# Attention phase: value projection gathered into one PSUM bank, with its evacuation and semaphore counts rewritten to match

A Trainium2 kernel in raw Bass, reviewed for correctness before it was run.

## The reference

~~~python
import numpy as np
import jax
import jax.numpy as jnp
def _softmax(x, axis=-1):
    return jax.nn.softmax(x, axis=axis)
def _gelu(x):
    return jax.nn.gelu(x, approximate=True)
def _silu(x):
    return jax.nn.silu(x)
def _sigmoid(x):
    return jax.nn.sigmoid(x)
def _layernorm(x, axis=-1, eps=1e-05):
    m = jnp.mean(x, axis=axis, keepdims=True)
    v = jnp.var(x, axis=axis, keepdims=True)
    return (x - m) / jnp.sqrt(v + eps)
def _scatter_add(tgt, idx, src, axis=0):
    return tgt.at[idx].add(src)
def _segment_sum(src, seg, n):
    return jax.ops.segment_sum(src, seg, n)
kernel_name = 'mk_adaln_attn_ffn_d1_seqx_r8_91f478'
def setup_inputs(seed: int=0):
    np.random.seed(seed)
    _w = jnp.asarray
    def _rec_inputs():
        import jax
        import jax.numpy as jnp
        _rk = jax.random.key(seed)
        x = -0.000125 + 0.9999 * jax.random.normal(jax.random.fold_in(_rk, 1), (128, 32, 512), jnp.float32)
        _lenS = 32 - jax.random.randint(jax.random.fold_in(_rk, 7), (128,), 0, max(1, 32 // 4) + 1, jnp.int32)
        _lenS2 = 32 - jax.random.randint(jax.random.fold_in(_rk, 8), (128,), 0, max(1, 32 // 4) + 1, jnp.int32)
        cond_128 = 0.0061147 + 1.02565 * jax.random.normal(jax.random.fold_in(_rk, 11), (128, 128), jnp.float32)
        fside_S_0 = -0.022604 + 0.987366 * jax.random.normal(jax.random.fold_in(_rk, 12), (32,), jnp.float32)
        return (x, cond_128, fside_S_0)
    x, cond_128, fside_S_0 = _rec_inputs()
    def _L0_cond_setup():
        import jax, jax.numpy as jnp
        import numpy as np
        from jax import lax
        N, C_IN, L = (32, 32, 512)
        C_OUT, K, GROUPS = (32, 9, 4)
        C_DIM, PAD, STRIDE = (128, 4, 1)
        key = jax.random.key(seed)
        k1, k2, k3, k4, k5 = jax.random.split(key, 5)
        x = jax.random.normal(k1, (N, C_IN, L), dtype=jnp.float32)
        c = jax.random.normal(k2, (N, C_DIM), dtype=jnp.float32)
        weight = jax.random.normal(k3, (C_OUT, C_IN // GROUPS, K), dtype=jnp.float32)
        c_weight = jax.random.normal(k4, (C_OUT, C_DIM), dtype=jnp.float32)
        bias = jax.random.normal(k5, (C_OUT,), dtype=jnp.float32)
        return {'x': x, 'c': c, 'weight': weight, 'c_weight': c_weight, 'bias': bias}
    _L0_cond_all = _L0_cond_setup()
    _L0_cond_in = {k: v for k, v in _L0_cond_all.items() if k in ('weight', 'c_weight')}
    del _L0_cond_all
    def _L0_attn_setup():
        import jax, jax.numpy as jnp
        import numpy as np
        HIDDEN = 512
        NH = 32
        NKV = 8
        HD = 128
        GS = 128
        BASE = 10000.0
        B, S = (2, 256)
        def _dequant(codes, scales):
            w = codes.astype(jnp.float32) - 8.0
            return w * jnp.repeat(scales, GS, axis=0)
        def _rope(x):
            s, d = (x.shape[2], x.shape[3])
            pos = jnp.arange(s, dtype=jnp.float32)
            inv_freq = 1.0 / BASE ** (jnp.arange(0, d, 2, dtype=jnp.float32) / d)
            f = pos[:, None] * inv_freq[None, :]
            cos = jnp.cos(f)[None, None]
            sin = jnp.sin(f)[None, None]
            xe = x[..., ::2]
            xo = x[..., 1::2]
            re = xe * cos - xo * sin
            ro = xo * cos + xe * sin
            return jnp.stack([re, ro], axis=-1).reshape(x.shape)
        key = jax.random.key(seed)
        ks = jax.random.split(key, 9)
        def codes(k, i, o):
            return jax.random.randint(k, (i, o), 0, 16, dtype=jnp.int32)
        def scales(k, i, o):
            return jax.random.uniform(k, (i // GS, o), dtype=jnp.float32) * 0.02
        return {'hidden_states': jax.random.normal(ks[0], (B, S, HIDDEN), jnp.float32), 'q_codes': codes(ks[1], HIDDEN, NH * HD), 'q_scales': scales(ks[2], HIDDEN, NH * HD), 'k_codes': codes(ks[3], HIDDEN, NKV * HD), 'k_scales': scales(ks[4], HIDDEN, NKV * HD), 'v_codes': codes(ks[5], HIDDEN, NKV * HD), 'v_scales': scales(ks[6], HIDDEN, NKV * HD), 'o_codes': codes(ks[7], NH * HD, HIDDEN), 'o_scales': scales(ks[8], NH * HD, HIDDEN)}
    _L0_attn_all = _L0_attn_setup()
    _L0_attn_in = {k: v for k, v in _L0_attn_all.items() if k in ('q_codes', 'q_scales', 'k_codes', 'k_scales', 'v_codes', 'v_scales', 'o_codes', 'o_scales')}
    del _L0_attn_all
    def _L0_cond2_setup():
        import jax, jax.numpy as jnp
        import numpy as np
        K = 8
        T = 1.0
        D_EMBD = 128
        IN_C = 32
        OUT_C = 32
        BS = 32
        H = 512
        HID = 128
        key = jax.random.key(seed)
        ks = jax.random.split(key, 10)
        s = lambda fan_in: 1.0 / np.sqrt(fan_in)
        return {'x': jax.random.normal(ks[0], (BS, IN_C, H), dtype=jnp.float32), 'embedding': jax.random.normal(ks[1], (BS, D_EMBD), dtype=jnp.float32), 'W0': jax.random.normal(ks[2], (D_EMBD, HID), dtype=jnp.float32) * s(D_EMBD), 'b0': jnp.zeros((HID,), dtype=jnp.float32), 'W1': jax.random.normal(ks[3], (HID, HID), dtype=jnp.float32) * s(HID), 'b1': jnp.zeros((HID,), dtype=jnp.float32), 'W2': jax.random.normal(ks[4], (HID, K), dtype=jnp.float32) * s(HID), 'b2': jnp.zeros((K,), dtype=jnp.float32), 'weight': jax.random.normal(ks[5], (K, OUT_C, IN_C, 1), dtype=jnp.float32) * s(IN_C), 'bias_k': jax.random.normal(ks[6], (K, OUT_C), dtype=jnp.float32) * 0.1}
    _L0_cond2_all = _L0_cond2_setup()
    _L0_cond2_in = {k: v for k, v in _L0_cond2_all.items() if k in ('W0', 'b0', 'W1', 'b1', 'W2', 'b2', 'weight', 'bias_k')}
    del _L0_cond2_all
    def _L0_ffn_setup():
        import jax, jax.numpy as jnp
        import numpy as np
        N_EXPERTS = 28
        TOP_K = 2
        RANK = 8
        LORA_ALPHA = 16
        SCALING = LORA_ALPHA / RANK
        TEMP = 1.0
        key = jax.random.key(seed)
        ks = jax.random.split(key, 5)
        B, S, D_IN, D_OUT = (4, 256, 512, 512)
        x = jax.random.normal(ks[0], (B, S, D_IN), dtype=jnp.float32)
        base_W = jax.random.normal(ks[1], (D_OUT, D_IN), dtype=jnp.float32) * (1.0 / np.sqrt(D_IN))
        gate_W = jax.random.normal(ks[2], (N_EXPERTS, D_IN), dtype=jnp.float32) * (1.0 / np.sqrt(D_IN))
        lora_A = jax.random.normal(ks[3], (N_EXPERTS, RANK, D_IN), dtype=jnp.float32) * (1.0 / np.sqrt(D_IN))
        lora_B = jax.random.normal(ks[4], (N_EXPERTS, D_OUT, RANK), dtype=jnp.float32) * 0.01
        return {'x': x, 'base_W': base_W, 'gate_W': gate_W, 'lora_A': lora_A, 'lora_B': lora_B}
    _L0_ffn_all = _L0_ffn_setup()
    _L0_ffn_in = {k: v for k, v in _L0_ffn_all.items() if k in ('base_W', 'gate_W', 'lora_A', 'lora_B')}
    del _L0_ffn_all
    return {'x': x, 'cond_128': cond_128, 'fside_S_0': fside_S_0, 'L0_cond_weight': _L0_cond_in['weight'], 'L0_cond_c_weight': _L0_cond_in['c_weight'], 'L0_attn_q_codes': _L0_attn_in['q_codes'], 'L0_attn_q_scales': _L0_attn_in['q_scales'], 'L0_attn_k_codes': _L0_attn_in['k_codes'], 'L0_attn_k_scales': _L0_attn_in['k_scales'], 'L0_attn_v_codes': _L0_attn_in['v_codes'], 'L0_attn_v_scales': _L0_attn_in['v_scales'], 'L0_attn_o_codes': _L0_attn_in['o_codes'], 'L0_attn_o_scales': _L0_attn_in['o_scales'], 'L0_cond2_W0': _L0_cond2_in['W0'], 'L0_cond2_b0': _L0_cond2_in['b0'], 'L0_cond2_W1': _L0_cond2_in['W1'], 'L0_cond2_b1': _L0_cond2_in['b1'], 'L0_cond2_W2': _L0_cond2_in['W2'], 'L0_cond2_b2': _L0_cond2_in['b2'], 'L0_cond2_weight': _L0_cond2_in['weight'], 'L0_cond2_bias_k': _L0_cond2_in['bias_k'], 'L0_ffn_base_W': _L0_ffn_in['base_W'], 'L0_ffn_gate_W': _L0_ffn_in['gate_W'], 'L0_ffn_lora_A': _L0_ffn_in['lora_A'], 'L0_ffn_lora_B': _L0_ffn_in['lora_B']}
def reference(x, cond_128, fside_S_0, L0_cond_weight, L0_cond_c_weight, L0_attn_q_codes, L0_attn_q_scales, L0_attn_k_codes, L0_attn_k_scales, L0_attn_v_codes, L0_attn_v_scales, L0_attn_o_codes, L0_attn_o_scales, L0_cond2_W0, L0_cond2_b0, L0_cond2_W1, L0_cond2_b1, L0_cond2_W2, L0_cond2_b2, L0_cond2_weight, L0_cond2_bias_k, L0_ffn_base_W, L0_ffn_gate_W, L0_ffn_lora_A, L0_ffn_lora_B):
    import jax
    import jax.numpy as jnp
    def _L0_cond_ref(x, c, weight, c_weight, bias):
        import jax, jax.numpy as jnp
        import numpy as np
        from jax import lax
        N, C_IN, L = (32, 32, 512)
        C_OUT, K, GROUPS = (32, 9, 4)
        C_DIM, PAD, STRIDE = (128, 4, 1)
        out = lax.conv_general_dilated(x, weight, window_strides=(STRIDE,), padding=[(PAD, PAD)], dimension_numbers=('NCH', 'OIH', 'NCH'), feature_group_count=GROUPS)
        ctx = jnp.einsum('nd,od->no', c, c_weight)
        out = out + ctx[:, :, None] + bias[None, :, None]
        return out
    def _L0_attn_ref(hidden_states, q_codes, q_scales, k_codes, k_scales, v_codes, v_scales, o_codes, o_scales):
        import jax, jax.numpy as jnp
        import numpy as np
        HIDDEN = 512
        NH = 32
        NKV = 8
        HD = 128
        GS = 128
        BASE = 10000.0
        B, S = (2, 256)
        def _dequant(codes, scales):
            w = codes.astype(jnp.float32) - 8.0
            return w * jnp.repeat(scales, GS, axis=0)
        def _rope(x):
            s, d = (x.shape[2], x.shape[3])
            pos = jnp.arange(s, dtype=jnp.float32)
            inv_freq = 1.0 / BASE ** (jnp.arange(0, d, 2, dtype=jnp.float32) / d)
            f = pos[:, None] * inv_freq[None, :]
            cos = jnp.cos(f)[None, None]
            sin = jnp.sin(f)[None, None]
            xe = x[..., ::2]
            xo = x[..., 1::2]
            re = xe * cos - xo * sin
            ro = xo * cos + xe * sin
            return jnp.stack([re, ro], axis=-1).reshape(x.shape)
        b, s, _ = hidden_states.shape
        q = hidden_states @ _dequant(q_codes, q_scales)
        k = hidden_states @ _dequant(k_codes, k_scales)
        v = hidden_states @ _dequant(v_codes, v_scales)
        q = q.reshape(b, s, NH, HD).transpose(0, 2, 1, 3)
        k = k.reshape(b, s, NKV, HD).transpose(0, 2, 1, 3)
        v = v.reshape(b, s, NKV, HD).transpose(0, 2, 1, 3)
        q = _rope(q)
        k = _rope(k)
        rf = NH // NKV
        k = jnp.repeat(k, rf, axis=1)
        v = jnp.repeat(v, rf, axis=1)
        scale = HD ** (-0.5)
        causal = jnp.tril(jnp.ones((s, s), dtype=bool))
        mask = jnp.where(causal, 0.0, -jnp.inf).astype(q.dtype)
        scores = jnp.einsum('bhqd,bhkd->bhqk', q, k) * scale + mask[None, None]
        attn = jax.nn.softmax(scores, axis=-1)
        out = jnp.einsum('bhqk,bhkd->bhqd', attn, v)
        out = out.transpose(0, 2, 1, 3).reshape(b, s, NH * HD)
        return out @ _dequant(o_codes, o_scales)
    def _L0_cond2_ref(x, embedding, W0, b0, W1, b1, W2, b2, weight, bias_k):
        import jax, jax.numpy as jnp
        import numpy as np
        K = 8
        T = 1.0
        D_EMBD = 128
        IN_C = 32
        OUT_C = 32
        BS = 32
        H = 512
        HID = 128
        h = jax.nn.gelu(embedding @ W0 + b0, approximate=False)
        h = jax.nn.gelu(h @ W1 + b1, approximate=False)
        att = jax.nn.softmax((h @ W2 + b2) / T, axis=-1)
        agg_w = jnp.einsum('bk,koi->boi', att, weight[..., 0])
        agg_b = att @ bias_k
        out = jnp.einsum('boi,bih->boh', agg_w, x) + agg_b[:, :, None]
        return out
    def _L0_ffn_ref(x, base_W, gate_W, lora_A, lora_B):
        import jax, jax.numpy as jnp
        import numpy as np
        N_EXPERTS = 28
        TOP_K = 2
        RANK = 8
        LORA_ALPHA = 16
        SCALING = LORA_ALPHA / RANK
        TEMP = 1.0
        B, S, D_in = x.shape
        xf = x.reshape(B * S, D_in)
        base = xf @ base_W.T
        logits = xf @ gate_W.T
        top_vals, top_idx = jax.lax.top_k(logits, TOP_K)
        top_probs = jax.nn.softmax(top_vals / TEMP, axis=-1)
        N = xf.shape[0]
        gate_full = jnp.zeros((N, N_EXPERTS), dtype=xf.dtype).at[jnp.arange(N)[:, None], top_idx].add(top_probs)
        h = jnp.einsum('nd,erd->ner', xf, lora_A)
        h = h * (gate_full * SCALING)[:, :, None]
        lora_out = jnp.einsum('ner,eor->no', h, lora_B)
        out = base + lora_out
        return out.reshape(B, S, -1)
    x = x + _L0_attn_ref(_L0_cond_ref(x, cond_128, L0_cond_weight, L0_cond_c_weight, fside_S_0), L0_attn_q_codes, L0_attn_q_scales, L0_attn_k_codes, L0_attn_k_scales, L0_attn_v_codes, L0_attn_v_scales, L0_attn_o_codes, L0_attn_o_scales)
    x = x + _L0_ffn_ref(_L0_cond2_ref(x, cond_128, L0_cond2_W0, L0_cond2_b0, L0_cond2_W1, L0_cond2_b1, L0_cond2_W2, L0_cond2_b2, L0_cond2_weight, L0_cond2_bias_k), L0_ffn_base_W, L0_ffn_gate_W, L0_ffn_lora_A, L0_ffn_lora_B)
    return x
_drawn_inputs = setup_inputs
def setup_inputs(seed=0):
    import zlib
    import numpy as np
    out = dict(_drawn_inputs(seed))
    spreads = {'L0_cond2_b0': (0.0, 0.71), 'L0_cond2_b1': (0.0, 0.471), 'L0_cond2_b2': (0.0, 0.1)}
    factors = {'L0_cond2_bias_k': 8.0,
     'L0_ffn_gate_W': 2.774,
     'L0_ffn_lora_A': 3.071,
     'L0_ffn_lora_B': 2.719}
    for name, (base, spread) in spreads.items():
        noise = np.random.default_rng([zlib.crc32(name.encode()), seed]).standard_normal(out[name].shape)
        drawn = base * np.exp(spread * noise) if base else spread * noise
        out[name] = jnp.asarray(drawn.astype(out[name].dtype))
    for name, factor in factors.items():
        out[name] = (out[name] * factor).astype(out[name].dtype)
    return out
~~~

## The kernel before

This version passed the check below.

Parts that the change does not touch are left out, as marked.

~~~python
from contextlib import ExitStack
import concourse.bass as bass
from concourse import mybir
F32 = mybir.dt.float32
F16 = mybir.dt.float16
BF16 = mybir.dt.bfloat16
I32 = mybir.dt.int32
U32 = mybir.dt.uint32
ALU = mybir.AluOpType
ACT = mybir.ActivationFunctionType
AX = mybir.AxisListType
P = 128
B, S, D = 128, 32, 512
TOKENS = B * S
TILES = TOKENS // P
TB = P // S
KT = D // P
CHUNK = 512
CHUNKS = TOKENS // CHUNK
CT = CHUNK // P
NKV, RF, HD = 8, 4, 128
TAPS, PAD, CGROUPS = 9, 4, 4
CG = S // CGROUPS
XP = D + 2 * PAD
WQ = 2048
WK, WV, WO, WKVO = 0, 512, 1024, 3072
QSTEP = WQ * NKV // TILES
WSTEP = WKVO * NKV // TILES
STEPS_G = TILES // NKV
WSCALE = 256.0
FSCALE = 64.0
SM_SCALE = float(HD) ** -0.5
EXPERTS, RANK, LORA = 28, 8, 2.0
ER = EXPERTS * RANK
EH = ER // 2
GL = EXPERTS + ER
COND_K = 8
PASSES = ((0, 0), (0, 1), (1, 0))
def layer(nc, a, out):
    w_codes = nc.dram_tensor("w_codes", [P, NKV * WQ], F16, kind="Internal").ap()
    w_split = nc.dram_tensor("w_split", [P, 2, NKV * WKVO], F16, kind="Internal").ap()
    ctx_rows = nc.dram_tensor("ctx_rows", [B, S], F32, kind="Internal").ap()
    aggb_rows = nc.dram_tensor("aggb_rows", [B, S], F32, kind="Internal").ap()
    aggw_rows = nc.dram_tensor("aggw_rows", [B, S * S], F32, kind="Internal").ap()
    with ExitStack() as ctx:
        bank = [ctx.enter_context(nc.psum_tensor(f"bank{n}", [P, 512], F32)) for n in range(8)]
        x1 = ctx.enter_context(nc.sbuf_tensor("x1", [P, TILES, D], F32))
        h_ctx = ExitStack()
        hT = h_ctx.enter_context(nc.sbuf_tensor("hT", [P, KT, 2, TOKENS], F16))
        with ExitStack() as c1:
            conv_w = c1.enter_context(nc.sbuf_tensor("conv_w", [P, 2, TAPS, P], F16))
# ... lines 52 to 58 left out
def setup(nc, a, bank, conv_w, ctx_rows, aggb_rows, aggw_rows):
    with ExitStack() as c:
        def sb(name, shape, dt=F32):
            return c.enter_context(nc.sbuf_tensor(name, shape, dt))
        def sem(name):
            return c.enter_context(nc.semaphore(name))
# ... lines 65 to 120 left out
        def _(act):
# ... lines 122 to 127 left out
            act.wait_ge(conv_loaded, 16 * TB * CGROUPS)
            act.activation(conv_w[:, 0], conv_f[:], ACT.Copy).then_inc(conv_hi, 1)
            for n, bias in enumerate((b0, b1)):
                act.wait_ge(hid_psum, n + 1)
# ... lines 132 to 135 left out
        def _(pe):
            pe.wait_ge(params_loaded, 16 * 12)
            pe.matmul(bank[0][:, 0:S], cond_T[:], cw_T[:], start=True, stop=True).then_inc(ctx_psum, 1)
            pe.matmul(bank[1][:, 0:B], w0[:], cond_T[:], start=True, stop=True).then_inc(hid_psum, 1)
            pe.wait_ge(hid_done, 1)
            pe.matmul(bank[2][:, 0:B], w1[:], hid[:, 0], start=True, stop=True).then_inc(hid_psum, 1)
            pe.wait_ge(hid_done, 2)
            pe.matmul(bank[3][:, 0:COND_K], hid[:, 1], w2[:], start=True, stop=True).then_inc(att_psum, 1)
            pe.wait_ge(att_step, 5)
            pe.transpose(bank[4][0:COND_K, 0:B], att[:], ident[:]).then_inc(att_T_psum, 1)
            pe.wait_ge(att_T_done, 1)
            for n in range(2):
                pe.matmul(bank[5 + n][:, :], att_T[:], kern[:, 512 * n:512 * (n + 1)],
                          start=True, stop=True).then_inc(agg_psum, 1)
            pe.matmul(bank[7][:, 0:S], att_T[:], kern_b[:], start=True, stop=True).then_inc(agg_psum, 1)
        @block.vector
        def _(dve):
            dve.wait_ge(ctx_psum, 1)
            dve.tensor_tensor(ctx_sb[:], bank[0][:, 0:S], fside[:], ALU.add).then_inc(ctx_added, 1)
            dve.wait_ge(conv_hi, 1)
            dve.tensor_tensor(conv_w[:, 1], conv_f[:], conv_w[:, 0], ALU.subtract).then_inc(conv_lo, 1)
            dve.wait_ge(att_psum, 1)
            dve.tensor_tensor(att[:], bank[3][:, 0:COND_K], b2[:], ALU.add).then_inc(att_step, 1)
            dve.wait_ge(att_step, 1)
            dve.tensor_reduce(stat[:, 0:1], att[:], AX.X, ALU.max).then_inc(att_max, 1)
            dve.wait_ge(att_max, 1)
            dve.tensor_scalar(att[:], att[:], stat[:, 0:1], None, ALU.subtract).then_inc(att_step, 1)
            dve.wait_ge(att_exp, 1)
            dve.reduce_sum(stat[:, 1:2], att[:], AX.X).then_inc(att_step, 1)
            dve.wait_ge(att_step, 3)
            dve.reciprocal(stat[:, 2:3], stat[:, 1:2]).then_inc(att_step, 1)
            dve.wait_ge(att_step, 4)
            dve.tensor_scalar(att[:], att[:], stat[:, 2:3], None, ALU.mult).then_inc(att_step, 1)
            dve.wait_ge(att_T_psum, 1)
            dve.tensor_copy(att_T[:], bank[4][0:COND_K, 0:B]).then_inc(att_T_done, 1)
# ... lines 171 to 175 left out
def conv_and_dequant(nc, a, bank, x1, hT, conv_w, ctx_rows, w_codes, w_split):
    with ExitStack() as c:
        def sb(name, shape, dt=F32):
            return c.enter_context(nc.sbuf_tensor(name, shape, dt))
        def sem(name):
            return c.enter_context(nc.semaphore(name))
# ... lines 182 to 203 left out
        ROUNDS = TILES // 2
# ... lines 205 to 208 left out
        def _(sp):
            def load_x(r):
                sp.dma_start(x1[:, bass.ds(2 * r, 2)], x_rows[bass.ds(2 * r, 2)].rearrange("t p l -> p t l")).then_inc(x_loaded, 16)
            def load(t, n):
                sp.dma_start(codes[:, n], a["codes"][bass.ds(t, 1)].rearrange("t p n -> p (t n)")).then_inc(codes_loaded[n], 16)
                sp.dma_start(w_f[:, n], a["scales"][bass.ds(t, 1)].rearrange("t n -> (t n)")
                             .partition_broadcast(P)).then_inc(codes_loaded[n], 16)
            def store(t, n):
                sp.wait_ge(w_lo, t + 1)
                sp.dma_start(w_codes[:, bass.ds(t * QSTEP, QSTEP)], wq16[:, n]).then_inc(w_stored[n], 16)
                sp.dma_start(w_split[:, :, bass.ds(t * WSTEP, WSTEP)], w_hl[:, n]).then_inc(w_stored[n], 16)
            load_x(0)
            for n in range(2):
# ... lines 222 to 234 left out
        def _(act):
            def split_x(t, r, n):
                act.wait_ge(x_loaded, 16 * (r + 1))
                act.activation(x_hl[:, n, 0, PAD:PAD + D], x1[:, bass.ds(t, 1)].rearrange("p t l -> p (t l)"),
                               ACT.Copy).then_inc(x_hi, 1)
            def rest(t, r, n, first):
                act.wait_ge(w_dequant, t + 1)
                act.activation(w_hl[:, n, 0], w_f[:, n], ACT.Copy, scale=WSCALE).then_inc(w_hi, 1)
                act.wait_ge(h_added, t + 1)
                act.activation(hT[:, :, 0, bass.ds(t * P, P)], h_f[:, n], ACT.Copy).then_inc(h_hi, 1)
            act.wait_ge(pads_zeroed, 1)
            split_x(0, 0, 0)
# ... lines 247 to 257 left out
        def _(pool):
            def split_x(t, n):
                pool.wait_ge(x_hi, t + 1)
                pool.tensor_tensor(x_hl[:, n, 1, PAD:PAD + D], x1[:, bass.ds(t, 1)].rearrange("p t l -> p (t l)"),
                                   x_hl[:, n, 0, PAD:PAD + D], ALU.subtract).then_inc(x_lo, 1)
            def split_h(t, n):
                pool.wait_ge(h_hi, t + 1)
                pool.tensor_tensor(hT[:, :, 1, bass.ds(t * P, P)], h_f[:, n], hT[:, :, 0, bass.ds(t * P, P)],
                                   ALU.subtract).then_inc(h_lo, 1)
            pool.memset(x_hl[:], 0.0).then_inc(pads_zeroed, 1)
            for n in range(2):
# ... lines 269 to 276 left out
        def _(dve):
            def work(t, r, n, first):
# ... lines 279 to 281 left out
                dve.scalar_tensor_tensor(out=w_f[:, n], in0=codes[:, n, QSTEP:], scalar=-8.0, in1=w_f[:, n],
                                         op0=ALU.add, op1=ALU.mult).then_inc(w_dequant, 1)
                dve.tensor_scalar(wq16[:, n], codes[:, n, 0:QSTEP], -8.0, None, ALU.add)
                dve.wait_ge(w_hi, t + 1)
                dve.scalar_tensor_tensor(out=w_hl[:, n, 1], in0=w_f[:, n], scalar=WSCALE, in1=w_hl[:, n, 0],
                                         op0=ALU.mult, op1=ALU.subtract).then_inc(w_lo, 1)
                dve.wait_ge(conv_psum, t + 1)
                if not first:
                    dve.wait_ge(h_lo, t - 1)
                dve.tensor_tensor(h_f[:, n], bank[n][:].rearrange("p (k t) -> p k t", k=KT),
                                  ctx_bc[:, bass.ds(t * P, P)].unsqueeze(1).broadcast_to([P, KT, P]),
                                  ALU.add).then_inc(h_added, 1)
            dve.wait_ge(ctx_loaded, 16)
            for n in range(2):
# ... lines 296 to 300 left out
        def _(pe):
            def conv(t, n, first):
# ... lines 303 to 305 left out
                for k in range(KT):
                    for tap in range(TAPS):
                        for xp, wp in PASSES:
                            mm = pe.matmul(bank[n][:, k * P:(k + 1) * P], x_hl[:, n, xp, k * P + tap:k * P + tap + P],
                                           conv_w[:, wp, tap], start=tap == 0 and (xp, wp) == PASSES[0],
                                           stop=tap == TAPS - 1 and (xp, wp) == PASSES[-1])
                mm.then_inc(conv_psum, 1)
            for n in range(2):
                conv(n, n, True)
# ... lines 315 to 317 left out
def attention(nc, c, a, bank, x1, hT, w_codes, w_split):
    def sb(name, shape, dt=F32):
        return c.enter_context(nc.sbuf_tensor(name, shape, dt))
    def sem(name):
        return c.enter_context(nc.semaphore(name))
    STEPS = NKV * CHUNKS
# ... lines 324 to 353 left out
    wo_loaded = sem("wo_loaded")
    k_psum = sem("k_psum")
    q_psum = sem("q_psum")
    q_scaled = sem("q_scaled")
    q_summed = sem("q_summed")
    q_total = sem("q_total")
    v_psum = sem("v_psum")
    scores_psum = sem("scores_psum")
    pv_psum = sem("pv_psum")
    o_psum = sem("o_psum")
    k_products = sem("k_products")
    k_rotated = sem("k_rotated")
    k_hi = sem("k_hi")
    k_ready = sem("k_ready")
    q_products = sem("q_products")
    q_rotated = sem("q_rotated")
    q_hi = sem("q_hi")
    q_lo = sem("q_lo")
    q_moved = sem("q_moved")
    q_ready = sem("q_ready")
    v_hi = sem("v_hi")
    v_rest = sem("v_rest")
    v_ready = sem("v_ready")
    sc_read = sem("sc_read")
    max_done = sem("max_done")
    shifted = sem("shifted")
    exp_done = sem("exp_done")
    sum_done = sem("sum_done")
    inv_done = sem("inv_done")
    probs = sem("probs")
    probs_hi = sem("probs_hi")
    probs_lo = sem("probs_lo")
    probs_T = sem("probs_T")
    probs_padded = sem("probs_padded")
    out_hi = sem("out_hi")
    out_ready = sem("out_ready")
    x1_added = sem("x1_added")
    block = c.enter_context(nc.Block())
    def w_cols(part, col, n):
        return w_g[:, part, col:col + n]
    def head_of(n):
        return n // CHUNKS if isinstance(n, int) else n >> 3
    def q_scale(n, tile, kt):
        head = head_of(n) if isinstance(n, int) else head_of(n) & (NKV - 1)
        return q_scales[:, bass.ds(head, 1), tile, kt]
# ... lines 399 to 404 left out
    def _(sp):
        for dst, src in ((cos2, a["cos2"]), (sin2, a["sin2"]), (cos_k, a["cos_k"]), (sin_k, a["sin_k"]),
                         (q_scales, a["q_scales"]), (mask_f, a["mask"]), (ident_f, a["ident"])):
            sp.dma_start(dst[:], src).then_inc(consts_loaded, 16)
        def load(cols, src, at, loaded):
            sp.dma_start(cols, src[..., bass.ds(at, cols.shape[-1])]).then_inc(loaded, 16)
        def load_k(g):
            load(w_g[:, :, WK:WV], w_split, g * WKVO + WK, wk_loaded)
        def load_q(g):
            load(w_q[:], w_codes, g * WQ, wq_loaded)
        def load_v(g):
            load(w_g[:, :, WV:WO], w_split, g * WKVO + WV, wv_loaded)
        def load_o(g):
            load(w_g[:, :, WO:WKVO], w_split, g * WKVO + WO, wo_loaded)
        load_k(0)
        load_q(0)
        load_v(0)
        load_o(0)
        with sp.Fori(1, NKV) as g:
            sp.wait_ge(q_psum, 4 * KT * CHUNKS * g)
            load_q(g)
            sp.wait_ge(k_psum, CHUNKS * g)
            load_k(g)
            sp.wait_ge(v_psum, 2 * CHUNKS * g)
            load_v(g)
            sp.wait_ge(o_psum, CT * CHUNKS * g)
            load_o(g)
    @block.tensor
    def _(pe):
        def tok(n):
            return n % CHUNKS * CHUNK if isinstance(n, int) else (n & (CHUNKS - 1)) * CHUNK
        def project_k(n):
            t0 = tok(n)
            pe.wait_ge(wk_loaded, 16 * (head_of(n) + 1))
            if not isinstance(n, int) or n > 0:
                pe.wait_ge(v_ready, 2 * n)
            i = 0
            for kt in range(KT):
                for wp, hp in PASSES:
                    mm = pe.matmul(bank[4][:], w_cols(wp, WK + kt * HD, HD), hT[:, kt, hp, bass.ds(t0, CHUNK)],
                                   start=i == 0, stop=i == 3 * KT - 1)
                    i += 1
            mm.then_inc(k_psum, 1)
        def project_q(n, pair):
            t0 = tok(n)
            if pair == 0:
                pe.wait_ge(wq_loaded, 16 * (head_of(n) + 1))
            for tile in (2 * pair, 2 * pair + 1):
                for kt in range(KT):
                    if tile:
                        pe.wait_ge(q_scaled if kt < 2 else q_summed, 8 * n + 2 * tile - 1 + kt % 2)
                    for hp in range(2):
                        mm = pe.matmul(bank[kt][:], w_q[:, kt * 512 + tile * P:kt * 512 + (tile + 1) * P],
                                       hT[:, kt, hp, bass.ds(t0, CHUNK)], start=hp == 0, stop=hp == 1)
                    mm.then_inc(q_psum, 1)
        def project_v(n):
            t0 = tok(n)
            pe.wait_ge(wv_loaded, 16 * (head_of(n) + 1))
            for j in range(CT):
                if j == 2:
                    pe.wait_ge(k_ready, n + 1)
                dst = bank[5 - j // 2][:, j % 2 * 2 * HD:(j % 2 + 1) * 2 * HD]
                for kt in range(KT):
                    pe.matmul(dst, hT[:, kt, 0, bass.ds(t0 + j * P, P)], w_g[:, :, WV + kt * HD:WV + (kt + 1) * HD],
                              start=kt == 0, stop=kt == KT - 1, skip_group_check=True)
                    mm = pe.matmul(dst[:, 0:HD], hT[:, kt, 1, bass.ds(t0 + j * P, P)], w_cols(0, WV + kt * HD, HD),
                                   start=False, stop=kt == KT - 1, skip_group_check=True)
                if j % 2:
                    mm.then_inc(v_psum, 1)
        def scores(i):
            pe.wait_ge(k_ready, i + 1)
            pe.wait_ge(q_ready, 2 * i + 2)
            pe.matmul(bank[6][:], ident_b[:], mask_b[:].rearrange("p n s -> p (n s)"), start=True, stop=False,
                      skip_group_check=True)
            for j in range(CT):
                for kp, qp in PASSES:
                    for b in range(TB):
                        t = j * P + b * S
                        mm = pe.matmul(bank[6][b * S:(b + 1) * S, j * P:(j + 1) * P], k_hl[:, kp, t:t + S],
                                       q_hl[:, qp, :, t:t + S], start=False, stop=(kp, qp) == PASSES[-1] and j == CT - 1,
                                       skip_group_check=True)
            mm.then_inc(scores_psum, 1)
        def values(i, n=None):
            pe.wait_ge(probs_padded, i + 1)
            pe.wait_ge(v_ready, 2 * i + 2)
            if n is not None:
                pe.wait_ge(q_scaled, 8 * n + 8)
                pe.wait_ge(q_summed, 8 * n + 8)
            for j in range(CT):
                for m, (vp, pp) in enumerate(PASSES):
                    mm = pe.matmul(bank[j][:], v_hl[:, vp, j],
                                   pad_hl[:, (pp * CT + j) * RF:(pp * CT + j + 1) * RF].rearrange("p n b s -> p (n b s)"),
                                   start=m == 0, stop=m == 2)
                mm.then_inc(pv_psum, 1)
        def output(i, tiles, busy=True):
            if tiles[0] == 0:
                pe.wait_ge(wo_loaded, 16 * (head_of(i) + 1))
            for j in tiles:
                pe.wait_ge(out_ready, CT * i + j + 1)
                if j == 1 and busy:
                    pe.wait_ge(v_ready, 2 * i + 3)
                if j >= 2:
                    pe.wait_ge(x1_added, CT * i + j - 1)
                n = 0
                for h in range(RF):
                    for op, wp in PASSES:
                        mm = pe.matmul(bank[7 - j % 2 * 2][:], o_hl[:, op, j, h], w_o(wp, h), start=n == 0, stop=n == 3 * RF - 1)
                        n += 1
                mm.then_inc(o_psum, 1)
        def w_o(part, h):
            return w_cols(part, WO + h * D, D)
        pe.wait_ge(consts_ready, 2)
        project_k(0)
        project_q(0, 0)
        project_q(0, 1)
        project_v(0)
        scores(0)
        project_k(1)
        project_q(1, 0)
        project_q(1, 1)
        values(0, 1)
        project_v(1)
        with pe.Fori(1, STEPS - 1) as i:
            scores(i)
            project_k(i + 1)
            pe.wait_ge(out_ready, CT * i)
            project_q(i + 1, 0)
            output(i - 1, (0, 1))
            project_q(i + 1, 1)
            output(i - 1, (2, 3))
            values(i, i + 1)
            pe.wait_ge(x1_added, CT * i)
            project_v(i + 1)
        scores(STEPS - 1)
        output(STEPS - 2, range(CT))
        values(STEPS - 1)
        pe.wait_ge(x1_added, CT * (STEPS - 1))
        output(STEPS - 1, range(CT), busy=False)
    @block.vector
    def _(dve):
        def rotate_k(n):
            dve.wait_ge(k_psum, n + 1)
            dve.tensor_tensor(by_s(k_prod[:, 0]), by_s(bank[4][:]), table(cos_k), ALU.mult)
            for h in range(2):
                src = slice(64 * (1 - h), 64 * (2 - h))
                ins = dve.tensor_tensor(by_s(k_prod[64 * h:64 * (h + 1), 1]), by_s(bank[4][src, :]), table(sin_k, src), ALU.mult)
            ins.then_inc(k_products, 1)
        def sum_q(n, tile):
            for kt in range(2, KT):
                half = q_sum[:, tile % 2, kt - 2]
                dve.wait_ge(q_psum, 4 * KT * n + KT * tile + kt + 1)
                dve.wait_ge(q_scaled, 8 * n + 2 * tile + kt - 1)
                dve.scalar_tensor_tensor(out=half, in0=bank[kt][:], scalar=q_scale(n, tile, kt), in1=half,
                                         op0=ALU.mult, op1=ALU.add).then_inc(q_summed, 1)
        def rotate_q(n, stage):
            eo = stage % 2
            if eo == 0:
                dve.wait_ge(q_total, 4 * n + stage + 2)
            if stage >= 2:
                dve.wait_ge(q_lo, 4 * n + stage - 1)
            dve.tensor_tensor(by_s(prod[:, eo, 0]), by_s(q_sum[:, eo, 0]), table(cos2), ALU.mult)
            dve.tensor_tensor(by_s(prod[:, eo, 1]), by_s(q_sum[:, 1 - eo, 0]), table(sin2), ALU.mult).then_inc(q_products, 1)
        def gather_q(n, pair):
            even, odd = 2 * pair, 2 * pair + 1
            dve.wait_ge(q_lo, 4 * n + 2 * pair + 2)
            dve.tensor_copy(q_hl[0:64, :, odd], q_hl[64:128, :, even]).then_inc(q_moved, 1)
            dve.tensor_copy(q_hl[64:128, :, odd], y_hl[64:128])
            dve.wait_ge(q_moved, 2 * n + pair + 1)
            dve.tensor_copy(q_hl[64:128, :, even], y_hl[0:64]).then_inc(q_ready, 1)
        def finish_v(n):
            for half in range(2):
                src = bank[5 - half][:].rearrange("p (j w d) -> p w j d", j=2, w=2)
                rest = k_prod[:, half, 0:2 * HD].rearrange("p (j d) -> p j d", j=2)
                dve.wait_ge(v_hi, 2 * n + half + 1)
                dve.scalar_tensor_tensor(out=rest, in0=src[:, 0], scalar=1 / WSCALE, in1=v_hl[:, 0, 2 * half:2 * half + 2],
                                         op0=ALU.mult, op1=ALU.subtract).then_inc(v_rest, 1)
            for half in range(2):
                src = bank[5 - half][:].rearrange("p (j w d) -> p w j d", j=2, w=2)
                rest = k_prod[:, half, 0:2 * HD].rearrange("p (j d) -> p j d", j=2)
                dve.wait_ge(v_rest, 2 * n + half + 1)
                dve.scalar_tensor_tensor(out=v_hl[:, 1, 2 * half:2 * half + 2], in0=src[:, 1], scalar=1 / WSCALE, in1=rest,
                                         op0=ALU.mult, op1=ALU.add).then_inc(v_ready, 1)
        def softmax_exp(i):
            dve.wait_ge(scores_psum, i + 1)
            dve.transpose(sc[:], bank[6][:]).then_inc(sc_read, 1)
            dve.wait_ge(sc_read, i + 1)
            dve.tensor_reduce(stats[:, 0], by_s(sc[:]), AX.X, ALU.max).then_inc(max_done, 1)
            dve.wait_ge(max_done, i + 1)
            dve.tensor_tensor(by_s(sc[:]), by_s(sc[:]), stats[:, 0].unsqueeze(2).broadcast_to([P, CT * RF, S]),
                              ALU.subtract).then_inc(shifted, 1)
        def softmax_norm(i):
            dve.wait_ge(exp_done, i + 1)
            dve.reduce_sum(stats[:, 1], by_s(sc[:]), AX.X).then_inc(sum_done, 1)
            dve.wait_ge(sum_done, i + 1)
            dve.reciprocal(stats[:, 2], stats[:, 1]).then_inc(inv_done, 1)
            dve.wait_ge(inv_done, i + 1)
            dve.tensor_tensor(by_s(sc[:]), by_s(sc[:]), stats[:, 2].unsqueeze(2).broadcast_to([P, CT * RF, S]),
                              ALU.mult).then_inc(probs, 1)
        def softmax_T(i):
            dve.wait_ge(probs_lo, i + 1)
            dve.transpose(pT_hl[:].rearrange("p n s -> p (n s)"), p_hl[:].rearrange("p h n -> p (h n)")).then_inc(probs_T, 1)
        def finish_out(i):
            for j in range(CT):
                dve.wait_ge(out_hi, CT * i + j + 1)
                dve.tensor_tensor(o_hl[:, 1, j].rearrange("p h t -> p (h t)"), bank[j][:],
                                  o_hl[:, 0, j].rearrange("p h t -> p (h t)"), ALU.subtract).then_inc(out_ready, 1)
        def add_out(i, j):
            tile = (i % CHUNKS if isinstance(i, int) else i & (CHUNKS - 1)) * CT + j
            dst = x1[:, bass.ds(tile, 1)].rearrange("p t l -> p (t l)")
            dve.wait_ge(o_psum, CT * i + j + 1)
            dve.scalar_tensor_tensor(out=dst, in0=bank[7 - j % 2 * 2][:], scalar=1 / WSCALE, in1=dst,
                                     op0=ALU.mult, op1=ALU.add).then_inc(x1_added, 1)
        dve.wait_ge(consts_loaded, 16 * 7)
        dve.tensor_copy(mask_b[:], mask_f[:].unsqueeze(1).broadcast_to([P, CT * RF, S])).then_inc(consts_ready, 1)
        dve.tensor_copy(ident_b[:], ident_f[:]).then_inc(consts_ready, 1)
        def body(i, n, prior):
            def add(j):
                if prior is not None:
                    add_out(prior, j)
# ... lines 624 to 667 left out
    def _(pool):
        def rotate_k(n):
            pool.wait_ge(k_products, n + 1)
            pool.tensor_tensor(k_prod[:, 0], k_prod[:, 0], k_prod[:, 1], ALU.add).then_inc(k_rotated, 1)
        def finish_k(n):
            pool.wait_ge(k_hi, n + 1)
            pool.tensor_tensor(k_hl[:, 1], k_prod[:, 0], k_hl[:, 0], ALU.subtract).then_inc(k_ready, 1)
        def total_q(n, tile):
            pool.wait_ge(q_summed, 8 * n + 2 * tile + 2)
            pool.tensor_tensor(q_sum[:, tile % 2, 0], q_sum[:, tile % 2, 0], q_sum[:, tile % 2, 1],
                               ALU.add).then_inc(q_total, 1)
        def rotate_q(n, pair):
            for eo in range(2):
                pool.wait_ge(q_products, 4 * n + 2 * pair + eo + 1)
                pool.tensor_tensor(prod[:, eo, 0], prod[:, eo, 0], prod[:, eo, 1],
                                   ALU.add if eo else ALU.subtract).then_inc(q_rotated, 1)
            for eo in range(2):
                dst = y_hl if eo else q_hl[:, :, 2 * pair]
                pool.wait_ge(q_hi, 4 * n + 2 * pair + eo + 1)
                pool.tensor_tensor(dst[:, 1], prod[:, eo, 0], dst[:, 0], ALU.subtract).then_inc(q_lo, 1)
        def probs_low(i):
            pool.wait_ge(probs_hi, i + 1)
            pool.tensor_tensor(p_hl[:, 1], sc[:], p_hl[:, 0], ALU.subtract).then_inc(probs_lo, 1)
        pool.memset(pad_hl[:], 0.0).then_inc(pad_zeroed, 1)
        rotate_k(0)
# ... lines 693 to 711 left out
    def _(act):
        def exp(i):
            act.wait_ge(shifted, i + 1)
            act.activation(sc[:], sc[:], ACT.Exp, scale=SM_SCALE).then_inc(exp_done, 1)
        def k_high(n):
            act.wait_ge(k_rotated, n + 1)
            act.activation(k_hl[:, 0], k_prod[:, 0], ACT.Copy).then_inc(k_hi, 1)
        def probs_high(i):
            act.wait_ge(probs, i + 1)
            act.activation(p_hl[:, 0], sc[:], ACT.Copy).then_inc(probs_hi, 1)
        def scale_q(n, tile):
            if tile >= 2:
                act.wait_ge(q_products, 4 * n + 2)
            for kt in range(2):
                act.wait_ge(q_psum, 4 * KT * n + KT * tile + kt + 1)
                act.activation(q_sum[:, tile % 2, kt], bank[kt][:], ACT.Copy, scale=q_scale(n, tile, kt)).then_inc(q_scaled, 1)
        def q_high(n, stage):
            act.wait_ge(q_rotated, 4 * n + stage + 1)
            if stage == 3:
                act.wait_ge(q_ready, 2 * n + 1)
            dst = y_hl if stage % 2 else q_hl[:, :, stage]
            act.activation(dst[:, 0], prod[:, stage % 2, 0], ACT.Copy).then_inc(q_hi, 1)
        def pad(i):
            act.wait_ge(probs_T, i + 1)
            for b in range(TB):
                ins = act.activation(pad_hl[b * S:(b + 1) * S, :, b], pT_hl[b * S:(b + 1) * S], ACT.Copy)
            ins.then_inc(probs_padded, 1)
        def v_high(n):
            for half in range(2):
                act.wait_ge(v_psum, 2 * n + half + 1)
                act.activation(v_hl[:, 0, 2 * half:2 * half + 2],
                               bank[5 - half][:].rearrange("p (j w d) -> p w j d", j=2, w=2)[:, 0], ACT.Copy,
                               scale=1 / WSCALE).then_inc(v_hi, 1)
        def out_high(i, j):
            act.wait_ge(pv_psum, CT * i + j + 1)
            act.activation(o_hl[:, 0, j].rearrange("p h t -> p (h t)"), bank[j][:], ACT.Copy).then_inc(out_hi, 1)
        def body(i, n):
            exp(i)
            scale_q(n, 0)
            scale_q(n, 1)
            k_high(n)
            probs_high(i)
            q_high(n, 0)
            scale_q(n, 2)
            scale_q(n, 3)
            q_high(n, 1)
            pad(i)
            out_high(i, 0)
            q_high(n, 2)
            out_high(i, 1)
            q_high(n, 3)
            out_high(i, 2)
            out_high(i, 3)
            v_high(n)
# ... lines 766 to 785 left out
def mix_and_ffn(nc, c, a, bank, x1, aggb_rows, aggw_rows, out):
    def sb(name, shape, dt=F32):
        return c.enter_context(nc.sbuf_tensor(name, shape, dt))
    def sem(name):
        return c.enter_context(nc.semaphore(name))
# ... lines 791 to 835 left out
    ROUNDS = TILES // 2
    GATE_STEPS = 9
# ... lines 838 to 842 left out
    def _(sp):
        for dst, src in ((base_f, a["base_T"]), (gl_f, a["gl_T"]), (lb_f, a["lb_T"]), (ident, a["ident"]),
                         (iota, a["iota"].partition_broadcast(P))):
            sp.dma_start(dst[:], src).then_inc(w_loaded, 16)
        sp.dma_start(aggb[:], aggb_rows.rearrange("b s -> (b s)").partition_broadcast(P)).then_inc(w_loaded, 16)
        sp.wait_ge(mixw_zeroed, 1)
# ... lines 849 to 851 left out
        with sp.Fori(0, ROUNDS) as r:
            for n in range(2):
                t = 2 * r + n
                sp.wait_ge(res_done, t + 1)
                sp.dma_start(out_rows[bass.ds(t, 1)].rearrange("t p l -> p (t l)"), res[:, n]).then_inc(out_stored[n], 16)
        for n in range(2):
            sp.wait_ge(out_stored[n], 16 * ROUNDS)
    @block.tensor
    def _(pe):
        def mix(t, n):
            pe.wait_ge(xs_ready, t + 1)
            for k in range(KT):
                for i, (xp, wp) in enumerate(PASSES):
                    mm = pe.matmul(bank[n][:, k * P:(k + 1) * P], x_hl[:, n, xp, k * P:(k + 1) * P],
                                   mixw[:, wp, bass.ds(t, 1)].rearrange("p t o -> p (t o)"), start=i == 0, stop=i == 2)
            mm.then_inc(y_psum, 1)
        def gate_lora(t, n):
            pe.wait_ge(y_ready, t + 1)
            i = 0
            for k in range(KT):
                for yp, wp in PASSES:
                    mm = pe.matmul(bank[4 + n][:, 0:GL], y_hl[:, n, yp, k * P:(k + 1) * P], gl[:, wp, k],
                                   start=i == 0, stop=i == 3 * KT - 1)
                    i += 1
            mm.then_inc(gl_psum, 1)
        def base_out(t, n, first):
            if not first:
# ... lines 879 to 885 left out
        def lora_transpose(t, n):
            pe.wait_ge(lora_gated, t + 1)
            for h in range(2):
                mm = pe.transpose(bank[6 + n][0:EH, h * P:(h + 1) * P], lora[:, n, h * EH:(h + 1) * EH], ident[:])
            mm.then_inc(loraT_psum, 1)
        def lora_out(t, n):
            pe.wait_ge(loraT_ready, t + 1)
            for h in range(2):
                for i, (lp, wp) in enumerate(PASSES):
                    mm = pe.matmul(bank[2 + n][:], loraT[:, n, lp, h], lb[:, wp, h], start=False,
                                   stop=h == 1 and i == 2, skip_group_check=True)
            mm.then_inc(ffn_psum, 1)
        def body(t, n, first, last):
            gate_lora(t, n)
# ... lines 900 to 916 left out
    def _(act):
        def x_high(t, n):
            act.activation(x_hl[:, n, 0], tile_of(t), ACT.Copy).then_inc(xs_hi, 1)
        def y_high(t, n):
            act.wait_ge(y_added, t + 1)
            act.activation(y_hl[:, n, 0], y_f[:, n], ACT.Copy).then_inc(y_hi, 1)
        def exp(t, n):
            act.wait_ge(gate_step, GATE_STEPS * t + 3)
            act.activation(topv[:, n, 3:4], topv[:, n, 2:3], ACT.Exp).then_inc(gate_exp, 1)
        def lora_high(t, n):
            act.wait_ge(loraT_psum, t + 1)
            act.activation(loraT[:, n, 0], bank[6 + n][0:EH, 0:2 * P].rearrange("p (h t) -> p h t", h=2),
                           ACT.Copy).then_inc(loraT_hi, 1)
        act.wait_ge(w_loaded, 16 * 6)
        for dst, src, scale in splits:
            if src is mixw_f:
                act.wait_ge(mixw_loaded, 16 * TB)
            act.activation(dst[:, 0], src[:], ACT.Copy, scale=scale).then_inc(w_his, 1)
        x_high(0, 0)
        x_high(1, 1)
# ... lines 937 to 949 left out
    def _(pool):
        def x_low(t, n):
            pool.wait_ge(xs_hi, t + 1)
            pool.tensor_tensor(x_hl[:, n, 1], tile_of(t), x_hl[:, n, 0], ALU.subtract).then_inc(xs_ready, 1)
        def y_low(t, n):
            pool.wait_ge(y_hi, t + 1)
            pool.tensor_tensor(y_hl[:, n, 1], y_f[:, n], y_hl[:, n, 0], ALU.subtract).then_inc(y_ready, 1)
        pool.memset(mixw_f[:], 0.0).then_inc(mixw_zeroed, 1)
        x_low(0, 0)
# ... lines 959 to 966 left out
    def _(dve):
        def add_bias(t, n):
            dve.wait_ge(y_psum, t + 1)
            dve.scalar_tensor_tensor(out=y_f[:, n].rearrange("p (k t) -> p k t", k=KT),
                                     in0=bank[n][:].rearrange("p (k t) -> p k t", k=KT), scalar=1 / FSCALE,
                                     in1=aggb[:, bass.ds(t * P, P)].unsqueeze(1).broadcast_to([P, KT, P]),
                                     op0=ALU.mult, op1=ALU.add).then_inc(y_added, 1)
        def gate(t, n, last):
            count = [0]
# ... lines 976 to 998 left out
            dve.scalar_tensor_tensor(out=lora[:, n].rearrange("p (e r) -> p e r", r=RANK),
                                     in0=bank[4 + n][:, EXPERTS:GL].rearrange("p (e r) -> p e r", r=RANK),
                                     scalar=LORA / FSCALE, in1=gates[:, n, 0].unsqueeze(2).broadcast_to([P, EXPERTS, RANK]),
                                     op0=ALU.mult, op1=ALU.mult).then_inc(lora_gated, 1)
        def lora_low(t, n):
            dve.wait_ge(loraT_hi, t + 1)
# ... lines 1005 to 1034 left out
def kernel(**inputs):
# ... lines 1036 to 1064 left out
    arrays = {
# ... lines 1066 to 1087 left out
        "mask": np.tile(np.where(t > s, np.float32(-1e30), np.float32(0)), (TB, 1)),
# ... lines 1089 to 1091 left out
    aps = {k: nc.dram_tensor(f"in_{k}", v.shape, mybir.dt.from_np(v.dtype), kind="ExternalInput").ap()
           for k, v in arrays.items()}
    out = nc.dram_tensor("out", [TOKENS, D], F32, kind="ExternalOutput").ap()
# ... lines 1095 to 1098 left out
~~~

## The change

The value projection of a 512-token chunk now accumulates its three hi/lo passes directly in PSUM, and all four token tiles land side by side in `bank[5]`. One ScalarE copy and one VectorE subtraction then replace the two half-bank copies and four VectorE operations used before. `bank[4]` is left to K alone, so the waits that protected the shared bank are dropped. The hT slices are built once per chunk by `h_tiles`, ahead of the last output tiles, and reused across the passes.

~~~diff
--- before.py
+++ after.py
@@ -371,9 +371,8 @@
     q_lo = sem("q_lo")
     q_moved = sem("q_moved")
     q_ready = sem("q_ready")
     v_hi = sem("v_hi")
-    v_rest = sem("v_rest")
     v_ready = sem("v_ready")
     sc_read = sem("sc_read")
     max_done = sem("max_done")
     shifted = sem("shifted")
@@ -424,9 +423,9 @@
             sp.wait_ge(q_psum, 4 * KT * CHUNKS * g)
             load_q(g)
             sp.wait_ge(k_psum, CHUNKS * g)
             load_k(g)
-            sp.wait_ge(v_psum, 2 * CHUNKS * g)
+            sp.wait_ge(v_psum, CHUNKS * g)
             load_v(g)
             sp.wait_ge(o_psum, CT * CHUNKS * g)
             load_o(g)
     @block.tensor
@@ -435,10 +434,8 @@
             return n % CHUNKS * CHUNK if isinstance(n, int) else (n & (CHUNKS - 1)) * CHUNK
         def project_k(n):
             t0 = tok(n)
             pe.wait_ge(wk_loaded, 16 * (head_of(n) + 1))
-            if not isinstance(n, int) or n > 0:
-                pe.wait_ge(v_ready, 2 * n)
             i = 0
             for kt in range(KT):
                 for wp, hp in PASSES:
                     mm = pe.matmul(bank[4][:], w_cols(wp, WK + kt * HD, HD), hT[:, kt, hp, bass.ds(t0, CHUNK)],
@@ -456,22 +453,20 @@
                     for hp in range(2):
                         mm = pe.matmul(bank[kt][:], w_q[:, kt * 512 + tile * P:kt * 512 + (tile + 1) * P],
                                        hT[:, kt, hp, bass.ds(t0, CHUNK)], start=hp == 0, stop=hp == 1)
                     mm.then_inc(q_psum, 1)
-        def project_v(n):
-            t0 = tok(n)
+        def h_tiles(n):
+            return [[[hT[:, kt, hp, bass.ds(tok(n) + j * P, P)] for hp in range(2)] for kt in range(KT)] for j in range(CT)]
+        def project_v(n, h):
             pe.wait_ge(wv_loaded, 16 * (head_of(n) + 1))
             for j in range(CT):
-                if j == 2:
-                    pe.wait_ge(k_ready, n + 1)
-                dst = bank[5 - j // 2][:, j % 2 * 2 * HD:(j % 2 + 1) * 2 * HD]
+                i = 0
                 for kt in range(KT):
-                    pe.matmul(dst, hT[:, kt, 0, bass.ds(t0 + j * P, P)], w_g[:, :, WV + kt * HD:WV + (kt + 1) * HD],
-                              start=kt == 0, stop=kt == KT - 1, skip_group_check=True)
-                    mm = pe.matmul(dst[:, 0:HD], hT[:, kt, 1, bass.ds(t0 + j * P, P)], w_cols(0, WV + kt * HD, HD),
-                                   start=False, stop=kt == KT - 1, skip_group_check=True)
-                if j % 2:
-                    mm.then_inc(v_psum, 1)
+                    for hp, wp in PASSES:
+                        mm = pe.matmul(bank[5][:, j * HD:(j + 1) * HD], h[j][kt][hp],
+                                       w_cols(wp, WV + kt * HD, HD), start=i == 0, stop=i == 3 * KT - 1)
+                        i += 1
+            mm.then_inc(v_psum, 1)
         def scores(i):
             pe.wait_ge(k_ready, i + 1)
             pe.wait_ge(q_ready, 2 * i + 2)
             pe.matmul(bank[6][:], ident_b[:], mask_b[:].rearrange("p n s -> p (n s)"), start=True, stop=False,
@@ -485,9 +480,9 @@
                                        skip_group_check=True)
             mm.then_inc(scores_psum, 1)
         def values(i, n=None):
             pe.wait_ge(probs_padded, i + 1)
-            pe.wait_ge(v_ready, 2 * i + 2)
+            pe.wait_ge(v_ready, i + 1)
             if n is not None:
                 pe.wait_ge(q_scaled, 8 * n + 8)
                 pe.wait_ge(q_summed, 8 * n + 8)
             for j in range(CT):
@@ -501,9 +496,9 @@
                 pe.wait_ge(wo_loaded, 16 * (head_of(i) + 1))
             for j in tiles:
                 pe.wait_ge(out_ready, CT * i + j + 1)
                 if j == 1 and busy:
-                    pe.wait_ge(v_ready, 2 * i + 3)
+                    pe.wait_ge(v_ready, i + 2)
                 if j >= 2:
                     pe.wait_ge(x1_added, CT * i + j - 1)
                 n = 0
                 for h in range(RF):
@@ -516,26 +511,27 @@
         pe.wait_ge(consts_ready, 2)
         project_k(0)
         project_q(0, 0)
         project_q(0, 1)
-        project_v(0)
+        project_v(0, h_tiles(0))
         scores(0)
         project_k(1)
         project_q(1, 0)
         project_q(1, 1)
         values(0, 1)
-        project_v(1)
+        project_v(1, h_tiles(1))
         with pe.Fori(1, STEPS - 1) as i:
             scores(i)
             project_k(i + 1)
             pe.wait_ge(out_ready, CT * i)
             project_q(i + 1, 0)
             output(i - 1, (0, 1))
             project_q(i + 1, 1)
+            h = h_tiles(i + 1)
             output(i - 1, (2, 3))
             values(i, i + 1)
             pe.wait_ge(x1_added, CT * i)
-            project_v(i + 1)
+            project_v(i + 1, h)
         scores(STEPS - 1)
         output(STEPS - 2, range(CT))
         values(STEPS - 1)
         pe.wait_ge(x1_added, CT * (STEPS - 1))
@@ -571,20 +567,12 @@
             dve.tensor_copy(q_hl[64:128, :, odd], y_hl[64:128])
             dve.wait_ge(q_moved, 2 * n + pair + 1)
             dve.tensor_copy(q_hl[64:128, :, even], y_hl[0:64]).then_inc(q_ready, 1)
         def finish_v(n):
-            for half in range(2):
-                src = bank[5 - half][:].rearrange("p (j w d) -> p w j d", j=2, w=2)
-                rest = k_prod[:, half, 0:2 * HD].rearrange("p (j d) -> p j d", j=2)
-                dve.wait_ge(v_hi, 2 * n + half + 1)
-                dve.scalar_tensor_tensor(out=rest, in0=src[:, 0], scalar=1 / WSCALE, in1=v_hl[:, 0, 2 * half:2 * half + 2],
-                                         op0=ALU.mult, op1=ALU.subtract).then_inc(v_rest, 1)
-            for half in range(2):
-                src = bank[5 - half][:].rearrange("p (j w d) -> p w j d", j=2, w=2)
-                rest = k_prod[:, half, 0:2 * HD].rearrange("p (j d) -> p j d", j=2)
-                dve.wait_ge(v_rest, 2 * n + half + 1)
-                dve.scalar_tensor_tensor(out=v_hl[:, 1, 2 * half:2 * half + 2], in0=src[:, 1], scalar=1 / WSCALE, in1=rest,
-                                         op0=ALU.mult, op1=ALU.add).then_inc(v_ready, 1)
+            dve.wait_ge(v_hi, n + 1)
+            dve.scalar_tensor_tensor(out=v_hl[:, 1].rearrange("p j d -> p (j d)"), in0=bank[5][:], scalar=1 / WSCALE,
+                                     in1=v_hl[:, 0].rearrange("p j d -> p (j d)"), op0=ALU.mult,
+                                     op1=ALU.subtract).then_inc(v_ready, 1)
         def softmax_exp(i):
             dve.wait_ge(scores_psum, i + 1)
             dve.transpose(sc[:], bank[6][:]).then_inc(sc_read, 1)
             dve.wait_ge(sc_read, i + 1)
@@ -736,13 +724,10 @@
             for b in range(TB):
                 ins = act.activation(pad_hl[b * S:(b + 1) * S, :, b], pT_hl[b * S:(b + 1) * S], ACT.Copy)
             ins.then_inc(probs_padded, 1)
         def v_high(n):
-            for half in range(2):
-                act.wait_ge(v_psum, 2 * n + half + 1)
-                act.activation(v_hl[:, 0, 2 * half:2 * half + 2],
-                               bank[5 - half][:].rearrange("p (j w d) -> p w j d", j=2, w=2)[:, 0], ACT.Copy,
-                               scale=1 / WSCALE).then_inc(v_hi, 1)
+            act.wait_ge(v_psum, n + 1)
+            act.activation(v_hl[:, 0].rearrange("p j d -> p (j d)"), bank[5][:], ACT.Copy, scale=1 / WSCALE).then_inc(v_hi, 1)
         def out_high(i, j):
             act.wait_ge(pv_psum, CT * i + j + 1)
             act.activation(o_hl[:, 0, j].rearrange("p h t -> p (h t)"), bank[j][:], ACT.Copy).then_inc(out_hi, 1)
         def body(i, n):
~~~

## The check

The check is the build for the chip, then a run in the instruction-level simulator with its race detector on. The run must end, and the outputs must be finite and agree with the reference within bounds. The ways it can end:

A. it passes
B. a data race: two accesses to the same memory (SBUF, PSUM or DRAM) that nothing orders, a PSUM bank conflict among them
C. a semaphore race: a wait that different increments can meet, or an increment or clear that is not ordered with a wait and can change what the wait sees
D. deadlock or hang: instructions wait on each other for ever, whether the build finds the cycle, the simulator stops, or the run times out
E. NaN or inf turns up in an output or on the way
F. wrong values: finite, but they differ from the reference by more than the check allows
G. a read of memory that was never written or still holds another tile's data, or an access out of bounds
H. the build refuses the kernel: no space, an operand or instruction that the hardware rules do not allow, or a check of the builder such as low-precision accumulation
I. the chip stops the program with an error

## The review, before the run

**`bank[4]`, the dropped wait.** `project_k(n)` no longer waits on `v_ready`. V no longer writes this bank, so the only reader to protect is DVE `rotate_k(n-1)`. In the loop `project_k(i + 1)` follows `scores(i)`, which runs `pe.wait_ge(k_ready, i + 1)`. That increment comes from `finish_k(i)`, reached through `k_hi`, `k_rotated` and `k_products`, so `rotate_k(i)` has finished. `project_k(1)` follows `scores(0)` in the same way. Safe.

**`k_prod`.** V no longer uses it as scratch. `rotate_k(n)` overwrites it after `k_psum >= n + 1`. PE raised that after `scores(n-1)` had seen `k_ready >= n`, so Pool and ACT are done with the old contents. The wait on `k_ready` inside `project_v` protected `bank[4]`.

**`bank[5]`.** This bank is shared by V and by output tiles j = 1 and 3.
- Output tile 1 over V: in trip i, `output(i - 1, (0, 1))` waits `v_ready >= (i-1) + 2 = i + 1`. That is the single increment of `finish_v(i)`, which itself waited for ACT's `v_hi`.
- Tile 3 over tile 1: `x1_added >= CT*(i-1) + 2`, so `add_out(i-1, 1)` is done.
- V over tile 3: `pe.wait_ge(x1_added, CT * i)` before `project_v(i + 1, h)` means all four adds of step i-1 are done.
- `project_v(1)` over V(0): `values(0, 1)` waits `v_ready >= 1`.
- Tail: `output(STEPS - 2, ...)` waits `v_ready >= 64`, and 64 chunks give 64. The last output uses `busy=False` after `x1_added >= CT*(STEPS-1)`. Safe.

**`v_hl`.** `v_high(n)` waits `v_psum >= n + 1`, raised by the last matmul of `project_v(n)`. PE issues that after `values(n-1)`, so the old tile has been read. `values(n-1)` had waited `v_ready >= n`, which orders ACT's overwrite after DVE's read. `values(i)` waits `i + 1`, the full evacuation.

**Counts.** `v_psum`, `v_hi` and `v_ready` each rise once per chunk, and every visible wait was halved. The reload waits `CHUNKS * g`: chunks 0 to 8g-1 give exactly 8g. `v_rest` has no visible user left. Each of these semaphores has one producer engine with monotone thresholds.

**Deadlock.** The change removes two PE waits. The stronger `output` wait needs the whole of `finish_v(i)`. The old `project_k(i+1)` required that even earlier in the same trip, so the DVE order already supports it.

**PSUM flags.** Each j runs 12 matmuls, with `start=i == 0` and `stop=i == 3 * KT - 1`, and closes before the next j opens. By the Trainium skill's "PSUM — Partial Sum Buffer", a start clears the bank's written bits but not its data. Finished columns therefore survive, and no open group is hit. The conv stage already packs four groups into a bank in this way.

**Layout and numerics.** `for hp, wp in PASSES` gives hi·hi, hi·lo and lo·hi. Column `j*HD + d` matches `v_hl[:, 0].rearrange("p j d -> p (j d)")`. The `1 / WSCALE` factor appears in both the high copy and the residual. DVE reads one PSUM and one SBUF operand. Output is 512 fp32 columns, exactly one bank.

**Least trusted place.** `h = h_tiles(i + 1)` builds 4·4·2 = 32 slices with runtime offsets and holds them across `output(i - 1, (2, 3))` and `values`. The loop value does not change within a trip, so the addresses are right whenever they are computed. If each slice claims a register when it is built, 32 are live together beside the wait thresholds, and the build could run out. The old body used the same 32 distinct addresses but created each at its use. The text shown does not settle register capacity or when offsets are lowered.

The middle of the DVE body is not shown, but `finish_v` and `v_high` keep their names, arguments and positions.

Chances: A 83%, B 4%, C 1%, D 2%, E 0.5%, F 2%, G 1%, H 6%, I 0.5%.

Forecast: A

## The result

The version passed the check.

## Which parts matter

Each of these was run through the same check:

- the change without its part at lines 375 to 428 (from `v_rest = sem("v_rest")`) of the kernel before: deadlocked ("DeadlockException: Deadlock detected! / simulate(): machine quiescent with 8 timeline(s) still parked — deadlock: /   core 0 I-1565: parked on SemWait { wait: SyncWait { sync_type: semaphore, id: 139, ant_name: Some("wv_loaded"), wait_mode: sem_ge_reg, wait_value: None, wait_reg: Some("PE_tmp_1343") }, receive_overhead_ns: 12 }")

## Why

The check passed, so the build accepted the code, and the run ended with no race and with correct values. One further run left a single part of the change out, and it tests the count in SP's reload wait.

**Reload of the V weights.** `v_psum` now rises once per chunk, and `CHUNKS` is 4096 / 512 = 8. In SP's trip g = 1 the order is `load_q`, `load_k`, the wait on `v_psum`, then `load_v(1)`. In PE's trip i = 7, `project_v(8, h)` comes last and opens with a wait for `wv_loaded` ≥ 16 * (1 + 1) = 32. Only after its matmuls does it raise `v_psum`.

With `sp.wait_ge(v_psum, CHUNKS * g)`, SP needs 8, and chunks 0 to 7 supply exactly 8. The run without the part at lines 375 to 428 keeps `2 * CHUNKS * g`. SP then needs 16 while PE stands before chunk 8 with `v_psum` at 8. `wv_loaded` stays at 16 from `load_v(0)`, so each waits for the other. The tool message names `wv_loaded` on a register-held PE wait, which agrees. A threshold below `CHUNKS * g` would allow a reload over weights that chunk 8g - 1 may still be reading (not run).

**`v_ready`.** `values` waits `i + 1`. Had it kept `2 * i + 2`, `values(0, 1)` would need a second increment. That increment comes only after `project_v(1, h_tiles(1))`, which stands later in PE's own order, so PE would stop (not run).

**`bank[5]`.** V and output tiles 1 and 3 share it.
- Tile 1 over V: in loop trip i, `pe.wait_ge(v_ready, i + 2)` has the argument i - 1, so it asks for i + 1 and `finish_v(i)` is done. `finish_v(i)` itself waits for ACT through `v_hi`. One less would drop the explicit order against DVE's read and leave only whatever the omitted DVE lines provide (not run).
- V over tile 3: `pe.wait_ge(x1_added, CT * i)` precedes `project_v(i + 1, h)`.

**`bank[4]` and `k_prod`.** The removed waits guarded sharing with V. K alone remains. `scores(i)` waits `k_ready` ≥ i + 1 before `project_k(i + 1)`, and that increment stands at the end of `rotate_k`, `k_high` and `finish_k` for chunk i.

**Accumulation.** Each j opens with `start=i == 0` and ends at `stop=i == 3 * KT - 1` before the next j starts. By the Trainium skill's "PSUM — Partial Sum Buffer", the first matmul of a group clears written bits over the whole bank and leaves the data. A finished column block therefore survives. Interleaving the four tiles would have let one start clear another open group's bits, and its next matmul would overwrite a partial sum (not run).

**Values.** Both the high copy and the residual use `1 / WSCALE` over the same flattened `p (j d)` layout, so the two parts add up to V, apart from the rounding of the residual.

**Not settled.** The build accepted 32 slices held by `h_tiles` across `output` and `values`. The kernel before built its slices at their use and passed. No run shows whether the new three-pass body would also have been accepted that way, or what the early construction gains. The unused `v_rest` was restored together with the old SP wait, not alone; nothing visible waits on it, so the wait explains the deadlock. The middle of the DVE body is among the omitted lines.

## On a chip

The skill's PSUM page says that two engines on one bank and quadrant at the same time raise a hardware error and can return wrong data, so on a chip `bank[5]` depends on the `v_psum`, `v_hi`, `v_ready` and `x1_added` waits read above. No chip run is shown, and nothing shown measures whether the new form is faster.

## The review in hindsight

The forecast was right. The step that the further run bears on is the counting: "`v_psum`, `v_hi` and `v_ready` each rise once per chunk, and every visible wait was halved. The reload waits `CHUNKS * g`: chunks 0 to 8g-1 give exactly 8g." The run with the old SP wait left in deadlocked on `wv_loaded`, which confirms that the reload threshold had to change; the other thresholds were not run with their old counts.

The treatment of the dropped waits was also sound. For each one the review named what the wait had protected and then found the order that replaced it, `k_ready` through `scores` for `bank[4]` and `k_prod`.

The doubt about register use in `h_tiles` was marked as open, and H as a whole was given 6%. The build settled it in the kernel's favour, and the printed lines could not have done so.

## What to carry to other kernels

When a change alters how many times a semaphore is raised per step, list every wait on it in every engine's program, the DMA queue's reload loop included, and recompute each threshold. When the count falls, a reload wait that still asks for the old one may never be met; here the tool message showed PE parked on the loaded semaphore. When the count rises, a stale threshold can be met too early and let the reload overwrite data still in use.

When a wait is removed because two users no longer share a bank, name what it protected and find the remaining wait that orders the last reader before the next writer. When several accumulation groups that each open with a start share one PSUM bank, check that each group is finished before the next one starts.
